# A change to a kernel

A Trainium2 kernel in raw Bass. Each change is traced through the code before it is run; then its result is given, and at the end why.

## The inputs

The reference program's inputs, by name, type and shape:

~~~text
L0_attn_x: float32 [1, 8192, 512]
L0_attn_wq: float32 [512, 512]
L0_attn_bq: float32 [512]
L0_attn_wk: float32 [512, 512]
L0_attn_bk: float32 [512]
L0_attn_wv: float32 [512, 512]
L0_attn_bv: float32 [512]
L0_attn_wbeta: float32 [512, 16]
L0_attn_bbeta: float32 [16]
L0_attn_wo: float32 [512, 512]
L0_attn_bo: float32 [512]
L0_attn_w1: float32 [512, 2048]
L0_attn_b1: float32 [2048]
L0_attn_w2: float32 [2048, 512]
L0_attn_b2: float32 [512]
L0_attn_ln1_scale: float32 [512]
L0_attn_ln2_scale: float32 [512]
L0_ffn_Win: float32 [512, 64]
L0_ffn_bin_: float32 [64]
L0_ffn_W1: float32 [64, 16]
L0_ffn_b1: float32 [64, 16]
L0_ffn_W2: float32 [64, 16]
L0_ffn_b2: float32 [64]
L0_ffn_Wout: float32 [64, 512]
L0_ffn_bout: float32 [512]
~~~

## The kernel

This version passes the check below. Parts that the changes do not touch are left out, as marked.

~~~python
from contextlib import ExitStack
import concourse.bass as bass
import concourse.mybir as mybir
import numpy as np
F32 = mybir.dt.float32
F32R = mybir.dt.float32r
ALU = mybir.AluOpType
ACT = mybir.ActivationFunctionType
AX = mybir.AxisListType
P = 128
D = 512
NF = D // P
HEADS, HD = 16, 32
GROUPS = HEADS // 4
DFF = 2048
NM = DFF // P
TOK = 512
NB = TOK // P
# ... lines 19 to 28 left out
C_ID, C_GM, C_POW, C_END = 0, 128, 192, 204
# ... lines 30 to 42 left out
KINDS = ("v", "q", "k")
H_BANK, X_BANK, WIN_BANK = (3, 4, 5), (3, 4, 3, 4), 5
NG = 2 * GROUPS
def solver_slots(systems):
    slots = [[] for _ in range(2 * NC * systems)]
    turn = 1200
# ... lines 49 to 54 left out
        begin, end = max(0, 2 * (NC * (s - 1) - 8)), 2 * (NC * s - 8)
        share = sum(w for _, _, w in steps) / (end - begin - 1)
        credit, at = 0, 0
# ... lines 58 to 64 left out
def macaron(nc, a, consts, out, x1_d, z_d, heads_d, lt_d, xt_d):
    T = a["L0_attn_x"].shape[1]
    NT, NS = T // TOK, T // SUP
# ... lines 68 to 72 left out
    z_v = z_d.rearrange("(t b p) d -> t p b d", b=NB, p=P)
# ... lines 74 to 86 left out
    with ExitStack() as top:
        def sems(names):
            return [top.enter_context(nc.semaphore(n)) for n in names.split()]
        def sbuf(stack, name, shape, dt=F32):
            return stack.enter_context(nc.sbuf_tensor(name, shape, dt))
        bank = [top.enter_context(nc.psum_tensor(f"bank{i}", [P, 512], F32)) for i in range(8)]
# ... lines 93 to 96 left out
        b1t = sbuf(top, "b1t", [P, 8])
        w2t = sbuf(top, "w2t", [P, 8])
        bint = sbuf(top, "bint", [P, 1])
        b2t = sbuf(top, "b2t", [P, 1])
# ... lines 101 to 103 left out
        ident = cst[:, C_ID:C_GM]
        gmask = cst[:, C_GM:C_POW].rearrange("p (s i) -> p s i", s=2)
        neg_half, pos_half = cst[:, C_POW:C_POW + 4], cst[:, C_POW + 8:C_POW + 9]
        d_cst, d_par, o_zb2, a_half, v_fold, done1, done2 = sems("d_cst d_par o_zb2 a_half v_fold done1 done2")
        PAR = 16 * 14
        d_x, d_x1, (p_win, p_wout) = sems("d_x0 d_x1"), sems("d_s0 d_s1"), sems("p_win p_wout")
# ... lines 110 to 112 left out
        with ExitStack() as st:
# ... lines 114 to 130 left out
            bias = {n: sbuf(st, f"b{n}", [P, GROUPS]) for n in KINDS}
# ... lines 132 to 258 left out
        def pe_project(e):
            released = {}
            def bank_free(bk):
                if bk in released:
                    e.wait_ge(*released[bk])
            def turn_x(t, f):
                bk = X_BANK[f]
                e.wait_ge(a_y0, 4 * t + 4)
                bank_free(bk)
                for b in range(NB):
                    m = e.transpose(bank[bk][:, b * P:(b + 1) * P], Y[t % 2][:, b, f * P:(f + 1) * P], ident)
                m.then_inc(p_xt, 1)
                released[bk] = a_xT, 4 * t + f + 1
            def turn_h(t, f):
                bk = h_bank(t, f)
                e.wait_ge(a_y1, 4 * t + 4)
                bank_free(bk)
                for b in range(NB):
                    m = e.transpose(bank[bk][:, b * P:(b + 1) * P], Y[t % 2][:, b, f * P:(f + 1) * P], ident)
                m.then_inc(p_ht, 1)
                released[bk] = v_lo, 4 * t + f + 1
# ... lines 280 to 380 left out
        def act_project(e):
            def norm0(t, b):
# ... lines 383 to 386 left out
                e.activation(Y[i][:, b, :], X[i][:, b, :], ACT.Identity, bias=nm1[:, b:b + 1],
                             scale=rs1[:, b:b + 1]).then_inc(a_y0, 1)
            def norm1(t, b):
# ... lines 390 to 393 left out
                e.activation(Y[i][:, b, :], X[i][:, b, :], ACT.Identity, bias=sh1[:, b:b + 1],
                             scale=sc1[:, b:b + 1]).then_inc(a_y1, 1)
            def x_turned(t, f):
                e.wait_ge(p_xt, 4 * t + f + 1)
                if t and f == 0:
                    e.wait_ge(p_win, t)
                if f == 0 and t >= 2 and group_in(t - 2) is not None:
                    e.wait_ge(v_turn0, group_in(t - 2) + 1)
                if f == 2 and t >= 2 and group_out(t - 2) is not None:
                    e.wait_ge(d_xt0, 16 * (group_out(t - 2) + 1))
                e.activation(xT1[:, f, :], bank[X_BANK[f]][:, :], ACT.Copy).then_inc(a_xT, 1)
            def h_turned(t, f):
# ... lines 406 to 411 left out
                e.activation(hT1[0][:, f, :], bank[h_bank(t, f)][:, :], ACT.Copy,
                             scale=ln1[:, f:f + 1]).then_inc(a_hi, 1)
            def relus(t, *hs):
                for h in hs:
# ... lines 416 to 421 left out
                    e.activation(relu1[h % 2][:, :], bank[WIN_BANK][:, :], ACT.Relu, bias=b1t[:, h:h + 1],
                                 scale=w1t[:, h:h + 1]).then_inc(a_relu, 1)
            def evict(t, j):
# ... lines 425 to 428 left out
                if kind == "b":
                    if t:
                        proj_free(t, j)
                    e.activation(proj[slot][:, :], bank[bk][:, :], ACT.Identity,
                                 bias=bbeta[:, 0:1]).then_inc(a_ev, 1)
                elif kind == "v":
                    proj_free(t, j)
                    e.activation(proj[slot][:, :], bank[bk][:, :], ACT.Identity,
                                 bias=bias[kind][:, g4:g4 + 1]).then_inc(a_ev, 1)
                elif kind == "q":
# ... lines 439 to 441 left out
                    e.activation(qk[:, 0, :, g4, :], blocks(bank[bk][:, :]), ACT.Identity,
                                 bias=bias[kind][:, g4:g4 + 1]).then_inc(a_ev, 1)
                else:
# ... lines 445 to 448 left out
                    e.activation(rawk[:, :, g4, :], blocks(bank[bk][:, :]), ACT.Identity,
                                 bias=bias[kind][:, g4:g4 + 1]).then_inc(a_ev, 1)
# ... lines 451 to 464 left out
            def square(t, g4):
                n = 4 * t + g4
                e.wait_ge(v_K, n + 1)
                if n:
                    e.wait_ge(v_nrm, n)
                e.activation(sq[:, :, :], kb2[t % 2][:, :, g4, :], ACT.Square).then_inc(a_sq, 1)
# ... lines 471 to 559 left out
        def dve_project(e):
# ... lines 561 to 572 left out
            def shift0(t):
                e.wait_ge(o_rs0, 2 * t + 2)
                e.scalar_tensor_tensor(nm1[:, :], mv1[0][:, :, 0], -1.0, rs1[:, :],
                                       ALU.mult, ALU.mult).then_inc(v_nm0, 1)
# ... lines 577 to 582 left out
            def sums(t, *hs):
                for h in hs:
                    e.wait_ge(a_relu, 8 * t + h + 1)
                    if h == 0:
                        if t:
                            e.wait_ge(p_wout, 4 * t)
                        e.tensor_scalar(g1[:, :], relu1[0][:, :], w2t[:, 0:1], b2t[:, 0:1],
                                        ALU.mult, ALU.add).then_inc(v_g, 1)
                    else:
                        e.wait_ge(v_g, 8 * t + h)
                        e.scalar_tensor_tensor(g1[:, :], relu1[h % 2][:, :], w2t[:, h:h + 1], g1[:, :],
                                               ALU.mult, ALU.add).then_inc(v_g, 1)
            def add_ffn(t):
                for b in range(NB):
                    e.wait_ge(p_wout, 4 * t + b + 1)
# ... lines 598 to 610 left out
            def shift1(t):
                e.wait_ge(o_rs1, 4 * t + 2)
                e.scalar_tensor_tensor(sh1[:, :], mv1[1][:, :, 0], -1.0, sc1[:, :],
                                       ALU.mult, ALU.mult).then_inc(v_nm1, 1)
            def shift_x1(t):
                u = slice(NB * t, NB * t + NB)
                e.wait_ge(o_rs1, 4 * t + 4)
                e.scalar_tensor_tensor(nm_x1[:, u], mv1[1][:, :, 0], -1.0, rs_x1[:, u],
                                       ALU.mult, ALU.mult).then_inc(v_nm1, 1)
            def h_low(t, f):
                e.wait_ge(a_hi, 4 * t + f + 1)
                e.scalar_tensor_tensor(hT1[1][:, f, :], bank[h_bank(t, f)][:, :], ln1[:, f:f + 1], hT1[0][:, f, :],
                                       ALU.mult, ALU.subtract).then_inc(v_lo, 1)
# ... lines 624 to 646 left out
            def scale_k(t, g4):
# ... lines 648 to 654 left out
                e.tensor_tensor(K, K, nrm[:, u].unsqueeze(2).broadcast_to([P, TC, HD]), ALU.mult).then_inc(v_kn, 1)
# ... lines 656 to 662 left out
            def mask(t, n):
# ... lines 664 to 669 left out
                e.tensor_tensor(ltb[:, c, g4, :], gb[:, :, 1, :], gmask[:, 0:1, :].broadcast_to([P, 8, CH]),
                                ALU.mult).then_inc(v_lt, 1)
                e.tensor_tensor(pb[:, c, g4, :], gb[:, :, 0, :], gmask[:, 1:2, :].broadcast_to([P, 8, CH]),
                                ALU.mult).then_inc(v_P, 1)
            def system0(t):
                n = group_out(t)
                if n is not None:
                    e.wait_ge(o_sol0, SOLVES0 * (n + 1))
                    e.wait_ge(p_win, min(t + 2, NT))
# ... lines 679 to 685 left out
            def split(i):
                e.wait_ge(a_whi, i + 1)
                e.tensor_tensor(pieces1[i][2], stage1[i % 8], pieces1[i][1], ALU.subtract).then_inc(v_wlo, 1)
# ... lines 689 to 697 left out
            e.scalar_tensor_tensor(b1t[:, :], w1t[:, :], bint[:, 0:1], b1t[:, :],
                                   ALU.mult, ALU.add).then_inc(v_fold, 1)
# ... lines 700 to 717 left out
            e.tensor_tensor(wb4[:, :, :, 16:16 + GROUPS], wbeta4[:, :, :, 0:GROUPS], wb4[:, :, :, 0:GROUPS],
                            ALU.subtract).then_inc(v_wb, 1)
# ... lines 720 to 814 left out
        def pool_project(e):
# ... lines 816 to 822 left out
            def deviation1(t):
# ... lines 824 to 826 left out
                e.tensor_scalar(sc1[:, :], mv1[1][:, :, 1], 1.0 + RMS_EPS, RMS_EPS * LN_EPS,
                                ALU.mult, ALU.add).then_inc(o_rs1, 1)
# ... lines 829 to 839 left out
            def beta_k(t, g4):
# ... lines 841 to 847 left out
                e.tensor_tensor(kbuf[:, :, g4, :], kb2[t % 2][:, :, g4, :],
                                bg1[t % 2][:, :, g4:g4 + 1].broadcast_to([P, TC, HD]), ALU.mult).then_inc(o_kb, 1)
            def solve0(n, k):
# ... lines 851 to 858 left out
                if k % 2 == 0:
                    e.tensor_tensor(tt, N0[:, j + 1:CH, j:j + 1].broadcast_to([P, rows, j]),
                                    N0[:, j:j + 1, 0:j].broadcast_to([P, rows, j]), ALU.mult).then_inc(o_sol0, 1)
# ... lines 862 to 869 left out
            e.memset(b2t[:, :], 0.0).then_inc(o_zb2, 1)
# ... lines 871 to 907 left out
        H = sbuf(top, "H", [P, NB, D])
        h2 = sbuf(top, "h2", [P, 2 * NF, TOK], F32R)
        hT3 = h2[:, 0:NF, :], h2[:, NF:2 * NF, :]
        ss3 = sbuf(top, "ss3", [P, NB])
        ln2 = sbuf(top, "ln2", [P, NF])
        b1m = sbuf(top, "b1m", [P, NM])
# ... lines 914 to 939 left out
        FRONT, BACK = 0, 1
        d_bo, d_lt = sems("d_bo d_lt")
        d_A, d_B = sems("d_A0 d_A1 d_A2 d_A3"), sems("d_B0 d_B1 d_B2 d_B3")
        d_x1b, d_z = sems("d_xb0 d_xb1"), sems("d_z0 d_z1")
        d_w1s, (a_w1hi, o_w1lo) = sems("d_w1s0 d_w1s1"), sems("a_w1hi o_w1lo")
# ... lines 945 to 947 left out
        p_R, p_delta, p_state, p_o, p_wo = sems("p_R p_delta p_state p_o p_wo")
        a_wohi, a_y2, a_ohi = sems("a_wohi a_y2 a_ohi")
        a_delta, a_state = sems("a_delta0 a_delta1 a_delta2 a_delta3"), sems("a_state0 a_state1 a_state2 a_state3")
        v_turn, v_sol, v_back, v_z = sems("v_turn v_sol v_back v_z")
        v_olo = sems("v_olo0 v_olo1")
        o_s0, o_sol, o_yb = sems("o_s0 o_sol o_yb")
# ... lines 954 to 957 left out
        def sp_delta(e):
# ... lines 959 to 980 left out
            def load_x1(blk):
                i = blk % 2
                if blk >= 2:
                    e.wait_ge(a_y2, blk - 1)
                elif blk == 0:
                    e.wait_ge(v_z, 16)
                e.dma_start(x1b[i][:, :], x1_d[blk * P:(blk + 1) * P, :]).then_inc(d_x1b[i], 16)
# ... lines 988 to 998 left out
            e.dma_start(ln2[:, :], a["L0_attn_ln2_scale"].rearrange("(g p) -> p g", p=P), **SHORT).then_inc(d_bo, 16)
            load_x1(0)
            load_x1(1)
            for blk in range(NBLK + 1):
# ... lines 1003 to 1021 left out
                if 1 <= blk and blk + 1 < NBLK:
                    load_x1(blk + 1)
# ... lines 1024 to 1026 left out
                if blk == READY2:
                    for i in range(2):
                        e.wait_ge(d_z[i], 32)
                    e.dma_start(Z0[:, :, :], z_v[0]).then_inc(d_x[0], 16)
                    e.dma_start(b1m[:, :], a["L0_attn_b1"].rearrange("(g p) -> p g", p=P), **SHORT).then_inc(d_w3, 16)
                    e.dma_start(b2b[:, :], row(a["L0_attn_b2"], D)).then_inc(d_w3, 16)
                if READY2 + 2 < blk <= READY2 + 10:
# ... lines 1034 to 1036 left out
                    elif i == 4:
# ... lines 1038 to 1040 left out
        def pe_delta(e):
            def tiles(out, lhsT, rhs, first):
                made = []
                for n in range(out.shape[1]):
                    for h in range(4):
                        r = slice(32 * h, 32 * h + 32)
                        made.append(e.matmul(out[r, n, :], lhsT[r, n, :], rhs[r, n, :], start=first and n == 0,
                                             stop=True, skip_group_check=True))
                return made
# ... lines 1050 to 1063 left out
            def delta(j, h):
                made = tiles(place(h), nR[j % 2][:, own(h), :], sT[j][:, own(h), :], False)
                made[-1].then_inc(p_delta, 1)
                return made
# ... lines 1068 to 1075 left out
            def deltas(j, last=False):
                e.wait_ge(a_state[j], 1)
                made = delta(j, FRONT)
                made[1].then_inc(d_A[j], -32)
# ... lines 1080 to 1084 left out
                return made
            def emptied(made, j):
                made[2].then_inc(a_delta[j], -2)
                made[3].then_inc(d_B[j], -16)
            def states(j, last=False):
# ... lines 1090 to 1101 left out
                made = out_delta(j, BACK)
                made[1].then_inc(a_state[j], -2)
                made[-1].then_inc(p_o, 1)
# ... lines 1105 to 1124 left out
            with nc.Fori(0, NBLK - 1, 1, engines=bass.OrderedEngineSet([mybir.EngineType.PE]),
                         hint_back_edge=True, head_slot={mybir.EngineType.PE: 0}):
                made = deltas(2)
                emptied(made, 1)
                made[4].then_inc(v_olo[0], -1)
                made[5].then_inc(v_olo[1], -1)
# ... lines 1131 to 1145 left out
            e.wait_ge(v_hs, 4)
            for f in range(NF):
                for b in range(NB):
                    m = e.transpose(bank[TURN2[f]][:, b * P:(b + 1) * P], H[:, b, f * P:(f + 1) * P], ident)
                m.then_inc(p_ht3, 1)
# ... lines 1151 to 1153 left out
        def act_delta(e):
            def keys(c):
                e.wait_ge(p_R, c + 1)
                m = e.activation(heads(nR[c % 2][:, :, :]), bank[B_R][:, 0:P], ACT.Copy, scale=-1.0)
                if c == 0:
                    m.then_inc(a_state[0], 2)
            def delta(c):
                for h in range(2):
                    e.wait_ge(p_delta, 2 * c + h + 1)
                    e.activation(heads(de[c % 2][:, 2 * h:2 * h + 2, :]), bank[B_DELTA[h]][:, 0:P // 2],
                                 ACT.Copy).then_inc(a_delta[c % 4], 1)
            def state(c):
                for h in range(2):
                    e.wait_ge(p_state, 2 * c + h + 1)
                    e.activation(heads(sT[(c + 1) % 4][:, 2 * h:2 * h + 2, :]), bank[B_STATE[h]][:, 0:P // 2],
                                 ACT.Copy).then_inc(a_state[(c + 1) % 4], 1)
            def high(q):
# ... lines 1171 to 1173 left out
                e.activation(pair_half(oh[0], q), pair_bank(q), ACT.Copy).then_inc(a_ohi, 1)
            def normalize(blk):
# ... lines 1176 to 1179 left out
                e.activation(zb[i][:, :], x1b[i][:, :], ACT.Identity, bias=nm_x1[:, blk:blk + 1],
                             scale=rs_x1[:, blk:blk + 1]).then_inc(a_y2, 1)
            def split_wo(k):
                e.wait_ge(d_stage[k], STAGED2 + 16)
                e.activation(wo[0][:, k, :], stage2[k], ACT.Copy).then_inc(a_wohi, 1)
# ... lines 1185 to 1187 left out
            for c in range(CHUNKS):
# ... lines 1189 to 1195 left out
                elif at == 2:
# ... lines 1197 to 1203 left out
                if at == 1 and i is not None:
                    e.wait_ge(d_w1s[i % 2], 16 * (i // 2 + 1))
                    e.activation(pieces2[i][1], w1s[i % 2], ACT.Copy).then_inc(a_w1hi, 1)
                if at == 1 and READY2 < blk <= READY2 + NB:
                    b = blk - READY2 - 1
                    e.wait_ge(d_x[0], 16 * (NT // 2 + 1))
                    e.activation(H[:, b, :], Z0[:, b, :], ACT.Square, accum_out=ss3[:, b:b + 1]).then_inc(a_ss, 1)
                if at == 1 and READY2 + NB < blk <= READY2 + NB + AHEAD3:
                    i = blk - READY2 - NB - 1
                    e.wait_ge(d_stage[i], STAGED3[i] + 16)
                    e.activation(pieces3[i][1], stage3[i], ACT.Copy).then_inc(a_whi3, 1)
# ... lines 1215 to 1217 left out
            for f in range(NF):
                e.wait_ge(p_ht3, f + 1)
                e.activation(hT3[0][:, f, :], bank[TURN2[f]][:, :], ACT.Copy, scale=ln2[:, f:f + 1]).then_inc(a_hi3, 1)
        def dve_delta(e):
            def turn(s, n):
                if n == 0:
                    e.wait_ge(d_lt, 64 * (s + 1))
                if s:
                    e.wait_ge(v_back, 4 * (s - 1) + n + 1)
                e.transpose(sysb[:, n, :, :], lt[:, :, n, :].rearrange("p c i -> p i c")).then_inc(v_turn, 1)
# ... lines 1228 to 1234 left out
            def solve(s, kind, j):
# ... lines 1236 to 1238 left out
                if kind == "mul":
# ... lines 1240 to 1243 left out
                    e.tensor_tensor(tt, N[:, :, j + 1:CH, j:j + 1].broadcast_to([P, 3, rows, j]),
                                    N[:, :, j:j + 1, 0:j].broadcast_to([P, 3, rows, j]), ALU.mult).then_inc(v_sol, 1)
# ... lines 1246 to 1248 left out
            def solver(c, half):
                for s, kind, j in SLOTS[2 * c + half]:
                    if kind == "turn":
                        turn(s, j)
                    elif kind == "back":
# ... lines 1254 to 1256 left out
            def low(q):
                e.wait_ge(a_ohi, q + 1)
                e.tensor_tensor(pair_half(oh[1], q), pair_bank(q), pair_half(oh[0], q), ALU.subtract).then_inc(v_olo[q % 2], 1)
# ... lines 1260 to 1267 left out
            for k in range(NF):
                e.wait_ge(a_wohi, k + 1)
                m = e.tensor_tensor(wo[1][:, k, :], stage2[k], wo[0][:, k, :], ALU.subtract)
            m.then_inc(v_z, 16)
            for c in range(CHUNKS):
# ... lines 1273 to 1278 left out
                elif at == 2:
                    low(2 * blk)
                solver(c, 1)
                if at == 2 and blk == READY2 + NB + 1:
                    e.wait_ge(a_ss, 4)
                    e.tensor_scalar(ss3[:, :], ss3[:, :], 1.0 / D, RMS_EPS, ALU.mult, ALU.add).then_inc(v_ms, 1)
                if at == 2 and READY2 + NB + 2 <= blk < READY2 + 2 * NB + 2:
                    b = blk - READY2 - NB - 2
                    e.wait_ge(o_ms, 1)
                    e.tensor_scalar(H[:, b, :], Z0[:, b, :], ss3[:, b:b + 1], None, ALU.mult).then_inc(v_hs, 1)
            low(CHUNKS // 2 - 1)
            for f in range(NF):
                e.wait_ge(a_hi3, f + 1)
                e.scalar_tensor_tensor(hT3[1][:, f, :], bank[TURN2[f]][:, :], ln2[:, f:f + 1], hT3[0][:, f, :],
                                       ALU.mult, ALU.subtract).then_inc(v_lo3, 1)
            add_out(NBLK - 1)
        def pool_delta(e):
            def solve(s, kind, j):
# ... lines 1297 to 1299 left out
                if kind == "mul":
# ... lines 1301 to 1305 left out
                    e.tensor_tensor(tt, N[:, j + 1:CH, j:j + 1].broadcast_to([P, rows, j]),
                                    N[:, j:j + 1, 0:j].broadcast_to([P, rows, j]), ALU.mult).then_inc(o_sol, 1)
# ... lines 1308 to 1322 left out
            for c in range(CHUNKS):
# ... lines 1324 to 1326 left out
                solver(c, 0)
                i = piece2(blk)
                if at == 3 and i is not None:
                    e.wait_ge(a_w1hi, i + 1)
                    e.tensor_tensor(pieces2[i][2], w1s[i % 2], pieces2[i][1], ALU.subtract).then_inc(o_w1lo, 1)
                solver(c, 1)
                if at == 3 and blk == READY2 + NB + 1:
                    e.wait_ge(v_ms, 1)
                    e.tensor_tensor(ss3[:, :], ss3[:, :], neg_half, ALU.pow).then_inc(o_ms, 1)
            add_bo(NBLK - 1)
        with ExitStack() as st:
            gl = [sbuf(st, f"gl{i}", [P, TOK]) for i in range(2)]
            gh = [(sbuf(st, f"gh{i}", [P, TOK], F32R), sbuf(st, f"glo{i}", [P, TOK], F32R)) for i in range(2)]
# ... lines 1340 to 1365 stand in the diff
                if t >= 2:
                    e.wait_ge(d_x1[t % 2], 16 * ((NT + t) // 2))
                if t == 1:
# ... lines 1369 to 1392 stand in the diff
            e.wait_ge(d_x1[1 - LAST % 2], 16 * NT)
            e.wait_ge(d_x1[LAST % 2], 16 * (NT + NB - 1))
        def pe_dense(e):
            released = {}
# ... lines 1397 to 1420 stand in the diff
                m.then_inc(p_win, 1)
                released[6] = a_relu3, 8 * t + 8
            def ffn_out(t, b):
                bk = 6 + b % 2
                if b == 0:
                    e.wait_ge(v_g3, 8 * t + 8)
                bank_free(bk)
                e.matmul(bank[bk][:, :], g3[:, b * P:(b + 1) * P], wout[:, :],
                         start=True, stop=True).then_inc(p_wout, 1)
                released[bk] = v_o, 4 * t + b + 1
            def up(t, m):
                bk, c = (m + 1) % 2, slice(m * P, (m + 1) * P)
                for f in range(NF):
                    if m == 0:
                        e.wait_ge(v_lo3, 4 * t + f + 1)
                    if f == 0:
                        bank_free(bk)
                    r = product(e, bank[bk][:, :], (w1[0][:, f, c], w1[1][:, f, c]),
                                (hT3[0][:, f, :], hT3[1][:, f, :]), f == 0, f == NF - 1)
                r.then_inc(p_up, 1)
                released[bk] = a_gl, NM * t + m + 1
            def down(t, m):
                k = m % 2
                e.wait_ge(v_gl, NM * t + m + 1)
                if t == 0:
                    e.wait_ge(v_wlo3, m + 1)
                for b in range(NB):
                    if m == 0:
                        bank_free(2 + b)
                    r = product(e, bank[2 + b][:, :], [x[:, b * P:(b + 1) * P] for x in gh[k]],
                                (w2[0][:, m, :], w2[1][:, m, :]), m == 0, m == NM - 1)
                    if m == NM - 1:
                        released[2 + b] = v_x2, 4 * t + b + 1
                    if m == NM - 1 and t == LAST and b == 1:
                        r.then_inc(p_down, 1)
                r.then_inc(p_down, 1)
            def turn_half(k):
                e.wait_ge(a_y3, 4 * LAST + 2 * k + 2)
                for n in range(2):
                    bk = 6 + n
                    bank_free(bk)
                    for i in range(4):
# ... lines 1463 to 1471 stand in the diff
                m.then_inc(p_win, 1)
            def out_half(k):
                e.wait_ge(v_g3, 8 * (LAST + k) + 8)
                for b in (2 * k, 2 * k + 1):
                    bank_free(2 + b)
# ... lines 1477 to 1486 stand in the diff
                    ffn_out(t, 2 * (m - 8) + 1)
            released[0] = v_z, 8 * NBLK + 16
# ... lines 1489 to 1504 stand in the diff
                hidden_half(k)
            for k in range(2):
                out_half(k)
# ... lines 1508 to 1525 stand in the diff
                if n >= 2:
                    e.wait_ge(v_gl, n - 1)
                elif n == 0:
                    e.wait_ge(d_w3, SMALL3)
                e.activation(gl[k][:, :], bank[1 - k][:, :], ACT.Gelu_apprx_tanh, bias=b1m[:, m:m + 1]).then_inc(a_gl, 1)
                e.wait_ge(a_gl, n + 1)
                if n >= 2:
                    e.wait_ge(p_down, n - 1)
                e.activation(gh[k][0][:, :], gl[k][:, :], ACT.Copy).then_inc(a_gh, 1)
# ... lines 1535 to 1560 stand in the diff
                for b in (2 * k, 2 * k + 1):
                    e.wait_ge(o_zx, 4 * LAST + b + 1)
                    e.activation(H[:, b, :], Z[LAST % 2][:, b, :], ACT.Identity, bias=nm3[:, b:b + 1],
# ... lines 1564 to 1572 stand in the diff
                for h in hs:
                    n = 8 * (LAST + k) + h
                    if h == 0:
                        e.wait_ge(p_win, NT + LAST + k + 1)
                    e.wait_ge(v_g3, n - 1)
                    e.activation(relu3[h % 2][:, half(k)], bank[k][:, 0:HALF], ACT.Relu, bias=b1t[:, h:h + 1],
                                 scale=w1t[:, h:h + 1]).then_inc(a_relu3, 1)
            def split(i):
                e.wait_ge(d_stage[i % 8], STAGED3[i % 8] + 16 * (i // 8 + 1))
                e.activation(pieces3[i][1], stage3[i % 8], ACT.Copy).then_inc(a_whi3, 1)
            def ffn(t, m):
                if m == 1:
                    normalize(t, 0)
                    normalize(t, 1)
# ... lines 1587 to 1595 stand in the diff
                    relus(t, 2, 3, 4)
# ... lines 1597 to 1604 stand in the diff
                        split(m + AHEAD3)
                    if m == NM - 1 and t + 1 < NT:
                        h_turned(t + 1, 0)
# ... lines 1608 to 1616 stand in the diff
            normalize_half(0)
            turned_half(0)
            normalize_half(1)
            relus_half(0, 0, 1)
            turned_half(1)
            relus_half(0, 2, 3, 4, 5, 6, 7)
            relus_half(1, 0, 1, 2, 3, 4, 5, 6, 7)
        def dve_dense(e):
            def mean_square(t):
                e.wait_ge(a_ss, 4 * t + 4)
                e.tensor_scalar(ss3[:, :], ss3[:, :], 1.0 / D, RMS_EPS, ALU.mult, ALU.add).then_inc(v_ms, 1)
# ... lines 1628 to 1638 stand in the diff
                if n >= 2:
                    e.wait_ge(p_down, n - 1)
                e.tensor_tensor(gh[k][1][:, :], gl[k][:, :], gh[k][0][:, :], ALU.subtract).then_inc(v_gl, 1)
            def add_mlp(t):
                e.wait_ge(p_down, NM * t + NM)
                e.wait_ge(o_sb, 4 * t + 4)
                for b in range(NB):
                    e.tensor_tensor(Z[t % 2][:, b, :], bank[2 + b][:, :], Z[t % 2][:, b, :], ALU.add).then_inc(v_x2, 1)
            def stats(t, b):
                e.wait_ge(v_x2, 4 * t + b + 1)
                e.bn_stats(stats3[:, b, :], Z[t % 2][:, b, :]).then_inc(v_bn3, 1)
            def mean(t):
                e.wait_ge(v_bn3, 4 * t + 4)
                if t:
                    e.wait_ge(a_y3, 4 * t)
                for b in range(NB):
                    m = e.bn_aggr(mv3[:, b, :], stats3[:, b, :])
                m.then_inc(v_ag3, 1)
            def shift(t):
                e.wait_ge(o_rs3, 2 * t + 2)
                e.scalar_tensor_tensor(nm3[:, :], mv3[:, :, 0], -1.0, rs3[:, :], ALU.mult, ALU.mult).then_inc(v_nm3, 1)
            def sums(t, *hs):
                for h in hs:
                    e.wait_ge(a_relu3, 8 * t + h + 1)
# ... lines 1663 to 1673 stand in the diff
                e.wait_ge(o_xb3, 4 * t + b + 1)
                e.tensor_tensor(Z[t % 2][:, b, :], bank[6 + b % 2][:, :], Z[t % 2][:, b, :], ALU.add).then_inc(v_o, 1)
            def add_half(k):
                e.wait_ge(p_down, NM * NT + k)
                for b in (2 * k, 2 * k + 1):
                    e.wait_ge(o_sb, 4 * LAST + b + 1)
                    e.tensor_tensor(Z[LAST % 2][:, b, :], bank[2 + b][:, :], Z[LAST % 2][:, b, :],
                                    ALU.add).then_inc(v_x2, 1)
            def mean_half(k):
                e.wait_ge(v_bn3, 4 * LAST + 2 * k + 2)
                e.wait_ge(a_y3, 4 * LAST)
                for b in (2 * k, 2 * k + 1):
                    m = e.bn_aggr(mv3[:, b, :], stats3[:, b, :])
                m.then_inc(v_ag3, 1)
            def shift_half(k):
                c = slice(2 * k, 2 * k + 2)
                e.wait_ge(o_rs3, 2 * (LAST + k) + 2)
                e.scalar_tensor_tensor(nm3[:, c], mv3[:, c, 0], -1.0, rs3[:, c], ALU.mult, ALU.mult).then_inc(v_nm3, 1)
            def sums_half(k):
                g = g3[:, half(k)]
                for h in range(8):
                    n, r = 8 * (LAST + k) + h, relu3[h % 2][:, half(k)]
                    e.wait_ge(a_relu3, n + 1)
                    if h == 0:
                        e.wait_ge(p_wout, 4 * (NT + LAST))
                        e.tensor_scalar(g, r, w2t[:, 0:1], b2t[:, 0:1], ALU.mult, ALU.add).then_inc(v_g3, 1)
                    else:
                        e.wait_ge(v_g3, n)
                        e.scalar_tensor_tensor(g, r, w2t[:, h:h + 1], g, ALU.mult, ALU.add).then_inc(v_g3, 1)
            def split(i):
                e.wait_ge(a_whi3, i + 1)
                e.tensor_tensor(pieces3[i][2], stage3[i % 8], pieces3[i][1], ALU.subtract).then_inc(v_wlo3, 1)
            def ffn(t, m):
                if m == 0:
                    for b in range(NB):
                        stats(t, b)
# ... lines 1710 to 1715 stand in the diff
                    sums(t, 2, 3, 4)
                elif m == 7:
                    sums(t, 5, 6, 7)
                elif m in (8, 9):
                    add_ffn(t, 2 * (m - 8))
                    add_ffn(t, 2 * (m - 8) + 1)
            for i in range(AHEAD3):
                split(i)
            for t in range(NT):
                if t == 1:
                    e.wait_ge(done2, 5)
                for m in range(NM):
                    gelu_low(t, m)
                    if t == 0 and m + AHEAD3 < NP3:
                        split(m + AHEAD3)
                    if m == NM - 1 and t + 1 < NT:
                        h_low(t + 1, 0)
# ... lines 1733 to 1742 stand in the diff
                if t < LAST:
                    add_mlp(t)
            for k in range(2):
                add_half(k)
                if k:
                    shift_half(0)
                stats(LAST, 2 * k)
                stats(LAST, 2 * k + 1)
                mean_half(k)
            shift_half(1)
            for k in range(2):
                sums_half(k)
            for b in range(NB):
                e.wait_ge(p_wout, 4 * (NT + LAST) + b + 1)
                e.wait_ge(o_xb3, 4 * LAST + b + 1)
                e.tensor_tensor(Z[LAST % 2][:, b, :], bank[2 + b][:, :], Z[LAST % 2][:, b, :], ALU.add).then_inc(v_o, 1)
        def pool_dense(e):
            def inverse_root(t):
                e.wait_ge(v_ms, t + 1)
                e.tensor_tensor(ss3[:, :], ss3[:, :], neg_half, ALU.pow).then_inc(o_ms, 1)
            def add_x1(t, b):
# ... lines 1764 to 1772 stand in the diff
            def deviation(t):
                e.wait_ge(v_ag3, t + 1)
                if t:
                    e.wait_ge(a_y3, 4 * t)
                e.tensor_scalar(rs3[:, :], mv3[:, :, 1], LN_EPS, None, ALU.add).then_inc(o_rs3, 1)
                e.wait_ge(o_rs3, 2 * t + 1)
                e.tensor_tensor(rs3[:, :], rs3[:, :], neg_half, ALU.pow).then_inc(o_rs3, 1)
            def deviation_half(k):
                c = slice(2 * k, 2 * k + 2)
                e.wait_ge(v_ag3, LAST + k + 1)
                e.wait_ge(a_y3, 4 * LAST)
                e.tensor_scalar(rs3[:, c], mv3[:, c, 1], LN_EPS, None, ALU.add).then_inc(o_rs3, 1)
                e.wait_ge(o_rs3, 2 * (LAST + k) + 1)
                e.tensor_tensor(rs3[:, c], rs3[:, c], neg_half[:, 0:2], ALU.pow).then_inc(o_rs3, 1)
            def add_bout(t, b):
                e.wait_ge(a_y3, 4 * t + b + 1)
                e.tensor_tensor(Z[t % 2][:, b, :], Z[t % 2][:, b, :], boutb[:, :], ALU.add).then_inc(o_xb3, 1)
            for t in range(NT):
                if t == 1:
                    e.wait_ge(done2, 5)
# ... lines 1793 to 1802 left out
            for b in range(NB):
                add_bout(LAST, b)
        block = top.enter_context(nc.Block())
        @block.sync
        def _(e):
# ... lines 1808 to 1816 left out
            e.wait_ge(done2, 4)
            for s in d_z:
                e.wait_ge(s, 16 * (NBLK // 2))
            e.drain().then_inc(done2, 1)
            sp_dense(e)
        @block.scalar
        def _(e):
# ... lines 1824 to 1826 left out
            e.drain().then_inc(done2, 1)
            act_dense(e)
        @block.vector
        def _(e):
# ... lines 1831 to 1833 left out
            e.drain().then_inc(done2, 1)
            dve_dense(e)
        @block.gpsimd
        def _(e):
# ... lines 1838 to 1840 left out
            e.drain().then_inc(done2, 1)
            pool_dense(e)
        @block.tensor
        def _(e):
# ... lines 1845 to 1847 left out
            e.drain().then_inc(done2, 1)
# ... lines 1849 to 1853 left out
def kernel(**inputs):
# ... lines 1855 to 1871 left out
    z_d = nc.dram_tensor("z_scratch", (T, D), f32).ap()
# ... lines 1873 to 1878 left out
~~~

## The check

Each version is built for the chip and then run in the instruction-level simulator with its race detector on. The run must end, and the outputs must be finite and agree with the reference within bounds. A version can fail by a data race, a semaphore race, a deadlock, NaN or inf, wrong values, a read of memory that it has not written, or a refusal by the build. The simulator fills memory that was never written with NaN and refuses most reads of bytes that still belong to an earlier tile.

## Change 1, to the kernel above

~~~diff
--- before.py
+++ after.py
@@ -1340,26 +1340,32 @@
             xT3 = sbuf(st, "x2T", [P, NF, TOK])
             Z = [Z0, sbuf(st, "Z1", [P, NB, D])]
             w2 = sbuf(st, "w2_hi", [P, NM, D], F32R), sbuf(st, "w2_lo", [P, NM, D], F32R)
-            g3 = sbuf(st, "g3", [P, TOK])
+            HT = sbuf(st, "HT", [P, 4 * NF, NB, 32])
             stats3 = sbuf(st, "stats3", [P, NB, 6])
             mv3 = sbuf(st, "mv3", [P, NB, 2])
             rs3 = sbuf(st, "rs3", [P, NB])
             nm3 = sbuf(st, "nm3", [P, NB])
-            relu3 = [sbuf(st, f"relu3{i}", [P, TOK]) for i in range(2)]
+        work3 = HT[:, :, :, :].rearrange("p (w f) b i -> p w (f b i)", w=NB)
+        relu3, g3, junk3 = [work3[:, i, :] for i in range(2)], work3[:, 2, :], work3[:, 3, :]
         stage3 = [xT3[:, f, :] for f in range(NF)] + [Z[1][:, b, :] for b in range(NB)]
         pieces3 = [(a["L0_attn_w2"][m * P:(m + 1) * P, :], w2[0][:, m, :], w2[1][:, m, :]) for m in range(NM)]
         NP3 = len(pieces3)
         AHEAD3 = 3
         HALF, LAST = TOK // 2, NT - 1
+        MOVED = 16 * 16
+        def by_block(v):
+            return v.rearrange("p (a b i) -> p b a i", a=4, b=NB)
+        def in_order(v):
+            return v.rearrange("p (b a i) -> p b a i", a=4, b=NB)
         def half(k):
             return slice(k * HALF, (k + 1) * HALF)
-        d_H, d_w3 = sems("d_H d_w3")
+        d_H, d_w3, d_zH, d_x3, d_h3 = sems("d_H d_w3 d_zH d_x3 d_h3")
         SMALL3 = 16 * 2
         p_ht3, p_xt3, p_up, p_down = sems("p_ht3 p_xt3 p_up p_down")
         a_whi3, a_ss, a_hi3, a_xT3, a_gl, a_gh, a_y3, a_relu3 = sems(
             "a_whi3 a_ss a_hi3 a_xT3 a_gl a_gh a_y3 a_relu3")
-        v_wlo3, v_ms, v_hs, v_lo3, v_gl, v_x2, v_bn3, v_ag3, v_nm3, v_g3, v_o = sems(
-            "v_wlo3 v_ms v_hs v_lo3 v_gl v_x2 v_bn3 v_ag3 v_nm3 v_g3 v_o")
+        v_wlo3, v_ms, v_hs, v_lo3, v_gl, v_x2, v_bn3, v_ag3, v_nm3, v_g3, v_o, v_tx, v_th = sems(
+            "v_wlo3 v_ms v_hs v_lo3 v_gl v_x2 v_bn3 v_ag3 v_nm3 v_g3 v_o v_tx v_th")
         o_ms, o_zx, o_sb, o_rs3, o_xb3 = sems("o_ms o_zx o_sb o_rs3 o_xb3")
         def sp_dense(e):
             def load_z(t):
@@ -1369,24 +1375,52 @@
                     e.wait_ge(v_wlo3, NP3)
                 e.dma_start(Z[t % 2][:, :, :], z_v[t]).then_inc(d_x[t % 2], 16)
             def load_x1(t):
-                e.wait_ge(p_ht3, 4 * t + 4)
-                if t:
-                    e.wait_ge(p_xt3, 4 * t)
+                if t:
+                    e.wait_ge(v_tx, 4 * t)
+                else:
+                    e.wait_ge(p_ht3, 4)
                 e.dma_start(H[:, :, :], x1_v[t]).then_inc(d_H, 16)
+            def load_next(t):
+                e.wait_ge(o_zx, 4 * t)
+                e.dma_start(H[:, :, :], z_v[t]).then_inc(d_zH, 16)
+            def move(landed):
+                for a4 in range(4):
+                    for q in range(4):
+                        e.dma_start(xT3[32 * q:32 * q + 32, :, a4 * P:(a4 + 1) * P],
+                                    HT[32 * a4:32 * a4 + 32, q:4 * NF:4, :, :].rearrange("j f b i -> j f (b i)"),
+                                    ).then_inc(landed, 16)
+            def move_x(t):
+                e.wait_ge(v_tx, 4 * t + 4)
+                e.wait_ge(a_hi3, 4 * t + 8)
+                e.wait_ge(v_lo3, 4 * t + 8)
+                move(d_x3)
+            def move_h(t):
+                e.wait_ge(v_th, 4 * t)
+                if t >= 2:
+                    e.wait_ge(p_win, NT + t - 1)
+                else:
+                    e.wait_ge(v_wlo3, 12)
+                move(d_h3)
             def store(t):
                 e.wait_ge(v_o, 4 * t + 4)
                 e.dma_start(out_v[t], Z[t % 2][:, :, :]).then_inc(d_x1[t % 2], 16)
             def store_block(b):
                 e.wait_ge(v_o, 4 * LAST + b + 1)
                 e.dma_start(out_v[LAST][:, b, :], Z[LAST % 2][:, b, :]).then_inc(d_x1[LAST % 2], 16)
+            load_x1(0)
             for i in range(8, NP3):
                 e.wait_ge(v_wlo3, i - 8 + 1)
                 e.dma_start(stage3[i % 8], pieces3[i][0]).then_inc(d_stage[i % 8], 16)
             for t in range(NT):
-                load_x1(t)
+                if t:
+                    load_x1(t)
+                    move_x(t - 1)
+                if t + 1 < NT:
+                    load_next(t + 1)
                 if t:
                     store(t - 1)
                 if t + 1 < NT:
+                    move_h(t + 1)
                     load_z(t + 1)
             for b in range(NB):
                 store_block(b)
@@ -1397,24 +1431,8 @@
             def bank_free(bk):
                 if bk in released:
                     e.wait_ge(*released[bk])
-            def turn_h(t, f):
-                bk = 6 + f % 2
-                e.wait_ge(v_hs, 4 * t + 4)
-                bank_free(bk)
-                for b in range(NB):
-                    m = e.transpose(bank[bk][:, b * P:(b + 1) * P], H[:, b, f * P:(f + 1) * P], ident)
-                m.then_inc(p_ht3, 1)
-                released[bk] = v_lo3, 4 * t + f + 1
-            def turn_x(t, f):
-                bk = 6 + f % 2
-                e.wait_ge(a_y3, 4 * t + 4)
-                bank_free(bk)
-                for b in range(NB):
-                    m = e.transpose(bank[bk][:, b * P:(b + 1) * P], H[:, b, f * P:(f + 1) * P], ident)
-                m.then_inc(p_xt3, 1)
-                released[bk] = a_xT3, 4 * t + f + 1
             def hidden(t):
-                e.wait_ge(a_xT3, 4 * t + 4)
+                e.wait_ge(d_x3, MOVED * (t + 1))
                 bank_free(6)
                 for f in range(NF):
                     m = e.matmul(bank[6][:, :], win[:, f, :], xT3[:, f, :], start=f == 0, stop=f == NF - 1)
@@ -1463,9 +1481,9 @@
                         f, b = 2 * n + i // 2, 2 * k + i % 2
                         m = e.transpose(bank[bk][:, i * P:(i + 1) * P], H[:, b, f * P:(f + 1) * P], ident)
                     m.then_inc(p_xt3, 1)
-                    released[bk] = a_xT3, 4 * LAST + 2 * k + n + 1
+                    released[bk] = a_xT3, 2 * k + n + 1
             def hidden_half(k):
-                e.wait_ge(a_xT3, 4 * LAST + 2 * k + 2)
+                e.wait_ge(a_xT3, 2 * k + 2)
                 bank_free(k)
                 for f in range(NF):
                     m = e.matmul(bank[k][:, 0:HALF], win[:, f, :], xT3[:, f, half(k)], start=f == 0, stop=f == NF - 1)
@@ -1477,10 +1495,7 @@
                     e.matmul(bank[2 + b][:, :], g3[:, b * P:(b + 1) * P], wout[:, :],
                              start=True, stop=True).then_inc(p_wout, 1)
             def ffn(t, m):
-                if m in (3, 4):
-                    turn_x(t, 2 * (m - 3))
-                    turn_x(t, 2 * (m - 3) + 1)
-                elif m == 5:
+                if m == 5:
                     hidden(t)
                 elif m in (8, 9):
                     ffn_out(t, 2 * (m - 8))
@@ -1489,16 +1504,10 @@
             for t in range(NT):
                 for m in range(NM):
                     up(t, m)
-                    if m == NM - 1 and t + 1 < NT:
-                        turn_h(t + 1, 0)
-                        turn_h(t + 1, 1)
                     if m:
                         down(t, m - 1)
                     if t:
                         ffn(t - 1, m)
-                if t + 1 < NT:
-                    turn_h(t + 1, 2)
-                    turn_h(t + 1, 3)
                 down(t, NM - 1)
             for k in range(2):
                 turn_half(k)
@@ -1508,18 +1517,17 @@
         def act_dense(e):
             def square(t, b):
                 if b == 0:
-                    e.wait_ge(d_x[t % 2], 16 * ((NT + t) // 2 + 1))
-                    if t:
-                        e.wait_ge(v_hs, 4 * t)
-                        e.wait_ge(o_zx, 4 * t)
-                    if t >= 2:
-                        e.wait_ge(p_xt3, 4 * (t - 1))
-                e.activation(H[:, b, :], Z[t % 2][:, b, :], ACT.Square, accum_out=ss3[:, b:b + 1]).then_inc(a_ss, 1)
+                    e.wait_ge(d_zH, 16 * t)
+                    e.wait_ge(v_hs, 4 * t)
+                    if t == 1:
+                        e.wait_ge(done2, 5)
+                e.activation(junk3, H[:, b, :], ACT.Square, accum_out=ss3[:, b:b + 1]).then_inc(a_ss, 1)
             def h_turned(t, f):
-                e.wait_ge(p_ht3, 4 * t + f + 1)
                 if f == 0:
+                    e.wait_ge(d_h3, MOVED * t)
                     e.wait_ge(p_up, NM * t)
-                e.activation(hT3[0][:, f, :], bank[6 + f % 2][:, :], ACT.Copy, scale=ln2[:, f:f + 1]).then_inc(a_hi3, 1)
+                e.activation(in_order(hT3[0][:, f, :]), by_block(xT3[:, f, :]), ACT.Copy,
+                             scale=ln2[:, f:f + 1]).then_inc(a_hi3, 1)
             def gelu(t, m):
                 n, k = NM * t + m, m % 2
                 e.wait_ge(p_up, n + 1)
@@ -1535,26 +1543,16 @@
             def normalize(t, b):
                 if b == 0:
                     e.wait_ge(v_nm3, t + 1)
-                    if t + 1 < NT:
-                        e.wait_ge(p_ht3, 4 * (t + 1) + 4)
-                    e.wait_ge(o_zx, 4 * t + 4)
+                    e.wait_ge(v_th, 4 * t + 4)
                 e.activation(H[:, b, :], Z[t % 2][:, b, :], ACT.Identity, bias=nm3[:, b:b + 1],
                              scale=rs3[:, b:b + 1]).then_inc(a_y3, 1)
-            def x_turned(t, f):
-                e.wait_ge(p_xt3, 4 * t + f + 1)
-                if f == 0:
-                    if t:
-                        e.wait_ge(p_win, NT + t)
-                    else:
-                        e.wait_ge(v_wlo3, NP3)
-                e.activation(xT3[:, f, :], bank[6 + f % 2][:, :], ACT.Copy).then_inc(a_xT3, 1)
             def relus(t, *hs):
                 for h in hs:
                     if h == 0:
                         e.wait_ge(p_win, NT + t + 1)
                     if 8 * t + h >= 2:
                         e.wait_ge(v_g3, 8 * t + h - 1)
-                    e.activation(relu3[h % 2][:, :], bank[6][:, :], ACT.Relu, bias=b1t[:, h:h + 1],
+                    e.activation(in_order(relu3[h % 2]), by_block(bank[6][:, :]), ACT.Relu, bias=b1t[:, h:h + 1],
                                  scale=w1t[:, h:h + 1]).then_inc(a_relu3, 1)
             def normalize_half(k):
                 e.wait_ge(v_nm3, LAST + k + 1)
@@ -1564,9 +1562,10 @@
                                  scale=rs3[:, b:b + 1]).then_inc(a_y3, 1)
             def turned_half(k):
                 for n in range(2):
-                    e.wait_ge(p_xt3, 4 * LAST + 2 * k + n + 1)
+                    e.wait_ge(p_xt3, 2 * k + n + 1)
                     if k == 0 and n == 0:
                         e.wait_ge(p_win, NT + LAST)
+                        e.wait_ge(v_lo3, 4 * NT)
                     e.activation(xT3[:, 2 * n:2 * n + 2, half(k)],
                                  bank[6 + n][:, :].rearrange("p (f x) -> p f x", f=2), ACT.Copy).then_inc(a_xT3, 1)
             def relus_half(k, *hs):
@@ -1587,9 +1586,6 @@
                 elif m == 2:
                     normalize(t, 2)
                     normalize(t, 3)
-                elif m in (3, 4):
-                    x_turned(t, 2 * (m - 3))
-                    x_turned(t, 2 * (m - 3) + 1)
                 elif m == 5:
                     relus(t, 0, 1)
                 elif m == 6:
@@ -1597,8 +1593,6 @@
                 elif m == 7:
                     relus(t, 5, 6, 7)
             for t in range(NT):
-                if t == 1:
-                    e.wait_ge(done2, 5)
                 for m in range(NM):
                     gelu(t, m)
                     if t == 0 and m + AHEAD3 < NP3:
@@ -1608,9 +1602,9 @@
                         h_turned(t + 1, 1)
                     if t:
                         ffn(t - 1, m)
-                    if t + 1 < NT and m in (12, 13):
-                        square(t + 1, 2 * (m - 12))
-                        square(t + 1, 2 * (m - 12) + 1)
+                    if t + 1 < NT and m in (8, 9):
+                        square(t + 1, 2 * (m - 8))
+                        square(t + 1, 2 * (m - 8) + 1)
                 if t + 1 < NT:
                     h_turned(t + 1, 2)
                     h_turned(t + 1, 3)
@@ -1628,11 +1622,25 @@
             def scale_h(t):
                 e.wait_ge(o_ms, t + 1)
                 for b in range(NB):
-                    e.tensor_scalar(H[:, b, :], Z[t % 2][:, b, :], ss3[:, b:b + 1], None, ALU.mult).then_inc(v_hs, 1)
+                    e.tensor_scalar(H[:, b, :], H[:, b, :], ss3[:, b:b + 1], None, ALU.mult).then_inc(v_hs, 1)
+            def turn(b):
+                return e.transpose(HT[:, :, b, :], H[:, b, :])
+            def turn_h(t):
+                if t >= 2:
+                    e.wait_ge(p_wout, 4 * (NT + t - 1))
+                for b in range(NB):
+                    e.wait_ge(v_hs, 4 * t + b + 1)
+                    turn(b).then_inc(v_th, 1)
+            def turn_x(t):
+                if t:
+                    e.wait_ge(d_h3, MOVED * (t + 1))
+                for b in range(NB):
+                    e.wait_ge(a_y3, 4 * t + b + 1)
+                    turn(b).then_inc(v_tx, 1)
             def h_low(t, f):
                 e.wait_ge(a_hi3, 4 * t + f + 1)
-                e.scalar_tensor_tensor(hT3[1][:, f, :], bank[6 + f % 2][:, :], ln2[:, f:f + 1], hT3[0][:, f, :],
-                                       ALU.mult, ALU.subtract).then_inc(v_lo3, 1)
+                e.scalar_tensor_tensor(in_order(hT3[1][:, f, :]), by_block(xT3[:, f, :]), ln2[:, f:f + 1],
+                                       in_order(hT3[0][:, f, :]), ALU.mult, ALU.subtract).then_inc(v_lo3, 1)
             def gelu_low(t, m):
                 n, k = NM * t + m, m % 2
                 e.wait_ge(a_gh, n + 1)
@@ -1663,11 +1671,11 @@
                     if h == 0:
                         if t:
                             e.wait_ge(p_wout, 4 * (NT + t))
-                        e.tensor_scalar(g3[:, :], relu3[0][:, :], w2t[:, 0:1], b2t[:, 0:1],
+                        e.tensor_scalar(g3, relu3[0], w2t[:, 0:1], b2t[:, 0:1],
                                         ALU.mult, ALU.add).then_inc(v_g3, 1)
                     else:
                         e.wait_ge(v_g3, 8 * t + h)
-                        e.scalar_tensor_tensor(g3[:, :], relu3[h % 2][:, :], w2t[:, h:h + 1], g3[:, :],
+                        e.scalar_tensor_tensor(g3, relu3[h % 2], w2t[:, h:h + 1], g3,
                                                ALU.mult, ALU.add).then_inc(v_g3, 1)
             def add_ffn(t, b):
                 e.wait_ge(p_wout, 4 * (NT + t) + b + 1)
@@ -1710,6 +1718,8 @@
                     mean(t)
                 elif m == 1:
                     shift(t)
+                elif m == 3:
+                    turn_x(t)
                 elif m == 5:
                     sums(t, 0, 1)
                 elif m == 6:
@@ -1733,10 +1743,11 @@
                         h_low(t + 1, 1)
                     if t:
                         ffn(t - 1, m)
-                    if t + 1 < NT and m == 13:
+                    if t + 1 < NT and m == 10:
                         mean_square(t + 1)
-                    if t + 1 < NT and m == 14:
+                    if t + 1 < NT and m == 11:
                         scale_h(t + 1)
+                        turn_h(t + 1)
                 if t + 1 < NT:
                     h_low(t + 1, 2)
                     h_low(t + 1, 3)
@@ -1764,9 +1775,11 @@
                 z, n = Z[t % 2], 4 * t + b
                 if b == 0:
                     e.wait_ge(d_H, 16 * (t + 1))
-                    e.wait_ge(v_hs, 4 * t + 4)
                     if t == 0:
+                        e.wait_ge(v_hs, 4)
                         e.wait_ge(d_w3, SMALL3)
+                    else:
+                        e.wait_ge(d_x[t % 2], 16 * ((NT + t) // 2 + 1))
                 e.tensor_tensor(z[:, b, :], z[:, b, :], H[:, b, :], ALU.add).then_inc(o_zx, 1)
                 e.wait_ge(o_zx, n + 1)
                 e.tensor_tensor(z[:, b, :], z[:, b, :], b2b[:, :], ALU.add).then_inc(o_sb, 1)
~~~

### Trace

1. Hunks in order.
   - Allocation: `g3` and both `relu3` become views of a new `HT` [128,16,4,32]. `junk3` is the fourth view. New semaphores are `d_zH`, `d_x3`, `d_h3`, `v_tx`, `v_th`.
   - SP: `load_x1(0)` moves to the front. `load_next`, `move_x` and `move_h` are added.
   - PE: `turn_h` and `turn_x` are removed. `hidden` waits on `d_x3`, and the half counts of `p_xt3` and `a_xT3` restart at 0.
   - ACT: `square` reads H and writes `junk3`. `h_turned` reads xT3, `x_turned` goes, `relus` permutes, the `done2` wait moves, and squares move to m=8,9.
   - DVE: `scale_h` works in place. `turn_h` and `turn_x` are 32x32 transposes, `h_low` reads xT3, and the m=13,14 work moves to 10,11.
   - Pool: `add_x1` waits on `d_x` for t≥1.

2. Index check. The Trainium skill's VectorE page says that the DVE transposes independent 32x32 blocks. So HT[32a+j, g, b, i] = H[32a+i, b, 32g+j]. `move` takes g=q,q+4,q+8,q+12, so g=4f+q, and feature 128f+32q+j lands on partition 32q+j of xT3[:, f]. The column is 128a+32b+i, for token 128b+32a+i. `by_block` splits (a b i) and yields b,a,i; `in_order` splits (b a i). For a=1,b=2,i=3 the source column is 195 and the destination 291, which is 2*128+32+3. `hidden` carries the permuted order into bank 6 and `relus` undoes it. The half path still uses PE transposes in natural order. Values agree.

3. DMA legality. Each copy covers 32 partitions from dim 0, four f, and 512 contiguous bytes, fp32 to fp32. Sixteen DMAs at 16 each give 256 = `MOVED`. Waits are for whole multiples only, as the DMA page requires.

4. xT3 lifetime. `move_h(1)` waits `v_wlo3` 12: slots 0..3 were last used by pieces 8..11, and pieces 12..15 sit in Z1. `h_turned(1)` waits `d_h3` 256, and `h_low` follows through `a_hi3`. `move_x(0)` waits `a_hi3` 8 and `v_lo3` 8, both tile 1's last reads. `hidden(0)` waits `d_x3` 256. `move_h(2)` waits `p_win` NT+1, which is `hidden(0)`. At the end `turned_half(0)` waits `p_win` NT+LAST and `v_lo3` 4*NT. Every overwrite follows its last reader.

5. HT lifetime. Does `turn_x(0)`, which skips the `d_h3` wait, overwrite what `move_h(1)` still reads? DVE ran `h_low(1,*)` first, behind `a_hi3`, and ACT incremented that after `d_h3` 256. That chain closes it.
   `relus(0)` overwrites HT while `move_x(0)` might read: ACT waits `p_win` NT+1, and PE reached it after `d_x3` 256. `sums` writes g3 after `a_relu3`, the same chain. `turn_h(2)` waits `p_wout` 4*(NT+1), the fourth `ffn_out(0)`, so g3 has been read. `a_relu3` and `a_ss` cover the ACT writers.

6. `junk3` is HT[:,12:16]. `square(t+1)` at m=8,9 follows `relus(t-1)` in ACT's queue, hence `move_x(t-1)` has landed. `turn_h(t+1)` follows `mean_square`, which waits for four more `a_ss`. The four squares write the same junk bytes on ACT, back to back in pairs, two at m=8 and two at m=9. The PSUM page calls ScalarE's queue strict FIFO, and nobody reads the junk. Whether the race detector objects to such same-queue rewrites is not shown; no value depends on it.

7. First use of HT's address. `square(1)` waits `done2` 5. DVE's first `turn_h(1)` runs at t=0, before DVE's own `done2` wait, but it needs `v_hs`, `o_ms`, `v_ms` and `a_ss` 8, the last from ACT after `done2` 5. `move_h(1)` sits behind `v_th`. Nothing in ACT's first pass before m=8 touches HT.

8. H lifetime. Tile 0's x1 loads after `p_ht3` 4; Pool adds it. `load_next(1)` waits `o_zx` 4, `square(1)` waits `d_zH` 16, `scale_h` follows `o_ms`, and each `turn(b)` follows `v_hs` 4+b+1. `normalize(0)` waits `v_th` 4, `turn_x(0)` waits `a_y3` b+1, and `load_x1(1)` waits `v_tx` 4. For LAST, no `load_next` runs, and `normalize_half` waits `o_zx`. The cycle of users is closed.

9. Z. `add_x1(t)` for t≥1 waits `d_x[t%2]` at 16*((NT+t)//2+1), the count the old square used. For t=0 `v_hs` 4 implies that Z0 was loaded and read. `load_z` still waits for the store, or `v_wlo3` NP3 at t=1.

10. Progress. SP in trip t: `v_tx` 4t (DVE m=3), `a_hi3` 4t+4 (end of the previous trip), `o_zx` 4t+4, `v_o` 4t (DVE m=9), `v_th` 4t+4 (DVE m=11), then `move_h(t+1)`, needed by ACT at m=15. ACT at m=8 needs `d_zH`, behind `o_zx` only. At t=0 SP first passes stage waits up to `v_wlo3` 8, reached at DVE m=4. `hidden(t-1)` at m=5 needs `move_x`, issued after m=3. Pool's loop is left out, but the old chain already put `add_x1(t)` before `inverse_root(t+1)`. No cycle appears.

11. PSUM. Removing the turns leaves bank 6 for `hidden`, ACT's relu and `ffn_out`. `released[6]` goes `a_relu3` 8t+8, then `v_o` 4t+1, then `v_o` 4t+3, awaited by the next `hidden`. Bank 7 has only `ffn_out`. First use in trip 1 follows `down`'s `v_gl` waits, past the delta work of ACT and DVE. `turn_half` and `hidden_half` counts 2k+n+1 and 2k+2 match the restarted semaphores.

12. Counter aliasing. `move_x(t+1)` needs `move_h(t+2)` behind it, which needs `p_win` of `hidden(t)`, so no later `d_x3` increments meet an older wait. `move_h(t+1)` follows `square(t+1)`, after ACT passed its `d_h3` wait. `d_zH` is similarly separated.

13. Operands. Views have three free dimensions, as the solver's tensor operands do. The DVE transpose has a [128,512] input and a [128,16,32] output: equal counts, unlike ranks. The existing `turn` has equal ranks; the Trainium skill does not say whether the builder objects. Growth is 8192-6144=2048 bytes per partition; the full total cannot be formed.

14. Forecast: the riskiest new access is the transpose into HT over bytes that `move_h` or `move_x` read, closed by `a_hi3` behind `d_h3` and by `p_win` behind `d_x3`. The remaining doubts are the unequal ranks, the space and the junk rewrites. No fault is established, so a pass is expected.

Verdict before the run: it passes the check (chance of passing: 73 in 100).

### Result

The version was refused by the build.

~~~text
AssertionError: scalar_tensor_tensor: in0 lowers to [[2048, 128], [32, 4], [128, 4], [1, 32]], which has 3 free dimensions of more than one element; the compiler back end takes at most two besides the partition dimension (contiguous dimensions merge: slice or rearrange the operand so that they do, or issue one scalar_tensor_tensor per outer index) (the compiler back end: "ScalarTensorTensor instruction requires 2D or 3D inputs")
  line 1842, in macaron: @block.vector
  line 1848, in _: dve_dense(e)
  line 1742, in dve_dense: h_low(t + 1, 0)
  line 1642, in h_low: e.scalar_tensor_tensor(in_order(hT3[1][:, f, :]), by_block(xT3[:, f, :]), ln2[:, f:f + 1],
~~~

## Trying a fix

The message names `in0` of the `scalar_tensor_tensor` in `h_low`, first reached by `h_low(t + 1, 0)` at m = 15. The change made that operand `by_block(xT3[:, f, :])`, which walks b, a, i with steps 32, 128, 1 and counts 4, 4, 32. No neighbouring pair merges, so three free dimensions remain where this instruction takes two. `in_order(...)` is one contiguous run and merges, so the output and `in1` are not at fault. Step 13 justified the views by tensor operands of the solver, whose instruction is `tensor_tensor`. A repair needs the same values with at most two free dimensions: one instruction per b leaves [128, 4], [1, 32]. `v_lo3` must still rise once per f, on the last of the four. The other printed dense `scalar_tensor_tensor` operands fit: `g3` and `relu3` are contiguous.

~~~diff
--- before.py
+++ after.py
@@ -1640,6 +1640,9 @@
             def h_low(t, f):
                 e.wait_ge(a_hi3, 4 * t + f + 1)
-                e.scalar_tensor_tensor(in_order(hT3[1][:, f, :]), by_block(xT3[:, f, :]), ln2[:, f:f + 1],
-                                       in_order(hT3[0][:, f, :]), ALU.mult, ALU.subtract).then_inc(v_lo3, 1)
+                for b in range(NB):
+                    m = e.scalar_tensor_tensor(in_order(hT3[1][:, f, :])[:, b, :, :], by_block(xT3[:, f, :])[:, b, :, :],
+                                               ln2[:, f:f + 1], in_order(hT3[0][:, f, :])[:, b, :, :],
+                                               ALU.mult, ALU.subtract)
+                m.then_inc(v_lo3, 1)
             def gelu_low(t, m):
                 n, k = NM * t + m, m % 2
~~~

Each slice keeps a and i only, so every input has at most two free dimensions, and the four cover all 512 columns. One increment per f keeps every `v_lo3` count; `mean` already signals only its last `bn_aggr`. The scalar block and `turn_h(1)` were built before the refusal, which settles the permuted activations and the unequal ranks for the builder. The unsynchronised writes of `junk3` and the simulator's view of the transpose remain the main doubts. Chance of passing: 70 in 100.

The patched version failed with a data race.

~~~text
RaceCondition: Single-core race (core 0)
WRITE(HT) without proper synchronization with prior op WRITE(HT) which is Activation instruction #2233, but this WRITE is only synchronized with Activation instructions through #2230.
Prior Instruction I-7802 : ACT Activation wait:S[done2]>=5 out=[dt.float32@HT_set+1536:[[2048, 128], [1, 512]], dt.float32@ss3_set:[[4, 128], [1, 1]]] in=[dt.float32@H_set:[[2048, 128], [1, 512]], 0, 1, 0] func=ActivationFunctionType.Square  update:S[a_ss]++1
Current Instruction I-7803 : ACT Activation out=[dt.float32@HT_set+1536:[[2048, 128], [1, 512]], dt.float32@ss3_set+1:[[4, 128], [1, 1]]] in=[dt.float32@H_set+512:[[2048, 128], [1, 512]], 0, 1, 0] func=ActivationFunctionType.Square  update:S[a_ss]++1
~~~

### A second try, on top of the first

The first fault is gone: the build accepts the split `h_low`. Another one that it hid now shows, the doubt that step 6 left open. The message sets two ACT `Square` instructions against each other. I-7802, the prior one, reads `H` at offset 0 behind `done2` 5, so it is `square(1, 0)`; I-7803, the current one, reads `H` at 512, so it is `square(1, 1)`. Both write 512 elements at `HT` + 1536, which is `junk3`, with no wait between them. The change set this off by sending the output to one shared view; the old output `H[:, b, :]` differed per block. ACT needs its own completion before each rewrite. Before block b of tile t, `a_ss` has been raised 4t + b times. Across tiles the `v_hs` wait already gives this order, so a wait for b above 0 suffices.

~~~diff
--- before.py
+++ after.py
@@ -1522,4 +1522,6 @@
                     if t == 1:
                         e.wait_ge(done2, 5)
+                if b:
+                    e.wait_ge(a_ss, 4 * t + b)
                 e.activation(junk3, H[:, b, :], ACT.Square, accum_out=ss3[:, b:b + 1]).then_inc(a_ss, 1)
             def h_turned(t, f):
~~~

Tile 0 raises `a_ss` to 4, so `square(1, 1)` waits for 5, raised by the instruction before it. Each such wait needs only an earlier ACT instruction, so no cycle arises. Other rewrites of `HT` have a chain: `turn_x` through `v_th` and `a_y3`, `turn_h` through `a_ss` and, from tile 2 on, `p_wout`, `relus` through `p_win` or `v_g3`, `sums` through `a_relu3` and `v_g3`. The later tiles and the half path have not run yet, and they carry the remaining risk. Chance of passing: 79 in 100.

The patched version passed the check.

The run confirms both patches together: the split `h_low` builds, and the `a_ss` waits remove the race, so the fault is cured. It does not test the split alone for values, and the patched version was not run on a chip. The four squares of a tile can no longer overlap on ACT, although nobody reads `junk3`; the change itself is kept whole. No further place to mend shows in the printed lines.

## Why change 1 failed

The deciding rule comes from the build's message: a `scalar_tensor_tensor` operand may keep two free dimensions after merging. Before the change `h_low` read a whole PSUM bank row, one contiguous run, so the limit was never near.

The second fault has another rule, which comes from the race report: two ACT instructions that write the same SBUF bytes need the first one's completion ordered before the second, by a wait, a chain of waits or an explicit drain. Issue order in ACT's FIFO queue is not enough for the check. No output depended on which square wrote `junk3` last, so here the wait satisfies the check and changes no value. Before the change each square wrote its own block of `H`, so no two of a tile shared bytes.

On a chip. The build refuses this version, so no program exists and nothing reaches a chip.

The trace in hindsight. Step 13 went wrong: "Views have three free dimensions, as the solver's tensor operands do." A limit for one opcode was taken from another. Every printed `scalar_tensor_tensor` of the passing kernel has operands that merge to at most two free dimensions, such as `hT1[0][:, f, :]`, so none vouched for three. Step 2 computed columns for `by_block` but never wrote the view as steps and counts. Step 13 also overstated the case for `in_order`, which merges over a contiguous row.

Step 6 left the repeated `junk3` writes open, resting on FIFO issue and on the junk having no reader. The second run settled it: the race detector refuses them, whatever the values. The printed code offered a hint: `relus` waits on `v_g3` before it reuses a slice, a wait that guards the slice's reader and also orders the two writes. The unequal ranks of the transposes, doubted in step 13, were accepted, and the patched version passed with them.

Two smaller statements were false without causing a fault. Step 10 put `d_zH` "behind `o_zx` only", but from t = 1 on `load_next(t + 1)` also stands in SP's queue behind the waits of `load_x1(t)` and `move_x(t - 1)`. Step 11 said "Bank 7 has only `ffn_out`", but `turn_half` also writes banks 6 and 7, after `bank_free`.

To carry over. When a change feeds a rearranged view to an instruction, write its steps and counts, merge what is contiguous, and compare the free dimensions left with that opcode's own limit; a `tensor_tensor` or `activation` that takes three does not vouch for `scalar_tensor_tensor`. When it sends several ACT outputs to one SBUF scratch view, order each write after the completion of the one before, directly, through a chain of waits or by an explicit drain, even if nobody reads them. Matmuls that accumulate in one bank, as in `hidden`, are another case: the kernel issues them without such waits and passes.
